# A change to a kernel

A Trainium2 kernel in raw Bass. Each change is traced through the code before it is run; then its result is given, and at the end why.

## The inputs

From the reference program:

~~~python
kernel_name = 'mk_prb_d1_jaxref_r4_ac90a2'
_drawn_inputs = setup_inputs
def setup_inputs(seed: int=0):
    np.random.seed(seed)
    _w = jnp.asarray
    def _L0_attn_setup():
        import jax, jax.numpy as jnp
        import numpy as np
        EMBED_DIM = 256
        NUM_HEADS = 16
        HEAD_DIM = EMBED_DIM // NUM_HEADS
        B, T = (2, 512)
        key = jax.random.key(seed)
        ks = jax.random.split(key, 7)
        s = 0.02
        return {'x': jax.random.normal(ks[0], (B, T, EMBED_DIM), dtype=jnp.float32), 'Wq': jax.random.normal(ks[1], (EMBED_DIM, EMBED_DIM), dtype=jnp.float32) * s, 'bq': jax.random.normal(ks[2], (EMBED_DIM,), dtype=jnp.float32) * s, 'Wkv': jax.random.normal(ks[3], (2 * HEAD_DIM, EMBED_DIM), dtype=jnp.float32) * s, 'bkv': jax.random.normal(ks[4], (2 * HEAD_DIM,), dtype=jnp.float32) * s, 'Wo': jax.random.normal(ks[5], (EMBED_DIM, EMBED_DIM), dtype=jnp.float32) * s, 'bo': jax.random.normal(ks[6], (EMBED_DIM,), dtype=jnp.float32) * s}
    _L0_attn_in = _L0_attn_setup()
    def _L0_ffn_setup():
        import jax, jax.numpy as jnp
        import numpy as np
        from jax import lax
        TOP_K = 1
        key = jax.random.key(seed)
        ks = jax.random.split(key, 9)
        B, N, C = (4, 512, 256)
        E, L, R = (6, 100, 16)
        return {'feats': jax.random.normal(ks[0], (B, N, C), jnp.float32), 'A': jax.random.normal(ks[1], (E, L, R), jnp.float32) * 0.05, 'B': jax.random.normal(ks[2], (E, R, C), jnp.float32) * 0.05, 'w_gate': jax.random.normal(ks[3], (C, E), jnp.float32) * 0.02, 'wt_w': jax.random.normal(ks[4], (C, C), jnp.float32) * (1.0 / np.sqrt(C)), 'wt_b': jax.random.normal(ks[5], (C,), jnp.float32) * 0.01, 'wd_w': jax.random.normal(ks[6], (C, C), jnp.float32) * (1.0 / np.sqrt(C)), 'wd_b': jax.random.normal(ks[7], (C,), jnp.float32) * 0.01, 'scale': jnp.full((1,), 0.001, jnp.float32)}
    _L0_ffn_in = _L0_ffn_setup()
    _d = {'L0_attn_x': _L0_attn_in['x'], 'L0_attn_Wq': _L0_attn_in['Wq'], 'L0_attn_bq': _L0_attn_in['bq'], 'L0_attn_Wkv': _L0_attn_in['Wkv'], 'L0_attn_bkv': _L0_attn_in['bkv'], 'L0_attn_Wo': _L0_attn_in['Wo'], 'L0_attn_bo': _L0_attn_in['bo'], 'L0_ffn_A': _L0_ffn_in['A'], 'L0_ffn_B': _L0_ffn_in['B'], 'L0_ffn_w_gate': _L0_ffn_in['w_gate'], 'L0_ffn_wt_w': _L0_ffn_in['wt_w'], 'L0_ffn_wt_b': _L0_ffn_in['wt_b'], 'L0_ffn_wd_w': _L0_ffn_in['wd_w'], 'L0_ffn_wd_b': _L0_ffn_in['wd_b'], 'L0_ffn_scale': _L0_ffn_in['scale']}
    _x0 = _d['L0_attn_x']
    _d['L0_attn_x'] = jax.random.normal(jax.random.fold_in(jax.random.key(seed), 1), (16, 512, 256), dtype=_x0.dtype)
    del _x0
    return _d
def setup_inputs(seed=0):
    import zlib
    import numpy as np
    out = dict(_drawn_inputs(seed))
    spreads = {}
    factors = {'L0_attn_Wq': 8.0,
     'L0_attn_bq': 8.0,
     'L0_attn_Wkv': 8.0,
     'L0_attn_bkv': 8.0,
     'L0_attn_Wo': 8.0,
     'L0_attn_bo': 5.436,
     'L0_ffn_A': 8.0,
     'L0_ffn_B': 8.0,
     'L0_ffn_w_gate': 8.0,
     'L0_ffn_wt_w': 8.0,
     'L0_ffn_wt_b': 8.0,
     'L0_ffn_wd_w': 8.0,
     'L0_ffn_wd_b': 8.0}
    for name, (base, spread) in spreads.items():
        noise = np.random.default_rng([zlib.crc32(name.encode()), seed]).standard_normal(out[name].shape)
        drawn = base * np.exp(spread * noise) if base else spread * noise
        out[name] = jnp.asarray(drawn.astype(out[name].dtype))
    for name, factor in factors.items():
        out[name] = (out[name] * factor).astype(out[name].dtype)
    return out
~~~

## The kernel

This version passes the check below. Parts that the changes do not touch are left out, as marked.

~~~python
from contextlib import ExitStack
import concourse.bass as bass
from concourse import mybir
F32 = mybir.dt.float32
F16 = mybir.dt.float16
BF16 = mybir.dt.bfloat16
I32 = mybir.dt.int32
ALU = mybir.AluOpType
ACT = mybir.ActivationFunctionType
AX = mybir.AxisListType.X
XY = mybir.AxisListType.XY
NB = 16
T = 512
C = 256
H = 16
D = 16
NE = 6
NL = 100
NR = 16
ER = NE * NR
U0, K0, V0, WC = C, C + ER, C + ER + D, C + ER + D + 32
UKW = ER + D
LN_EPS = 1e-5
F32_EPS = 1.1920928955078125e-07
N1, N2 = 4, 3
PR = 12
LB = 44
LV = 12
NT = 64 * NB
SLOT = {
# ... lines 31 to 39 left out
    "o0": 131, "fo0": 131.6, "o1": 163, "fo1": 163.6, "st0": 165.2, "o2": 179, "fo2": 179.6, "o3": 183,
    "fo3": 183.6, "st1": 185.2,
}
FIRST = {
    "residual": -42, "q10": -52, "qe10": -51.4, "q11": -51, "qe11": -50.4, "qs1": -49.2, "qw1": -46.2,
    "qread": -38, "p": 1.2, "pte": 1.8, "a": 5.2, "mm": 5.8, "d0": 9.2, "dexp0": 9.8,
    "d1": 13.2, "dexp1": 13.8, "guard0": 14.8, "dlog0": 20.2, "radd0": 21.8,
}
LAST = {
    "o0": 125, "fo0": 125.6, "o1": 126, "fo1": 126.6, "st0": 127, "o2": 127.2, "fo2": 127.8, "o3": 128.2,
    "fo3": 128.8, "st1": 129,
}
SETUP = {
    "rng": -88, "rg": -87, "two": -86.5, "bs": -86, "scl": -85.5, "alpha": -60, "bw0": -34, "bwe0": -33.4,
    "bw1": -33.8, "bwe1": -33.3, "w2": -25, "w2e": -24.4,
}
HALF = {"ms": 1.3, "mt": 3.2, "mte": 3.8, "md": 4.4}
QUARTER = {"ot": 63.3, "ow": 64.2}
PARTH = {"lr": 66.2, "or": 66.3, "rec": 68.8, "lw": 69.4, "rb": 72.2, "on": 75.2}
PE_NAMES = ("ab", "pv", "rg", "bs", "bw0", "bw1", "w2", "xt0", "xt1", "uk0", "uk1", "q00", "q01", "q10",
            "q11", "vg", "vt", "mk", "s", "p", "a", "d0", "d1", "d2", "d3", "mt", "o0", "o1", "o2", "o3")
ACT_NAMES = ("root", "alpha", "bwe0", "bwe1", "w2e", "xte0", "xte1", "vge", "vte", "mke", "sexp", "pte", "dexp0",
             "dexp1", "dexp2", "dexp3", "dlog0", "dlog1", "mte", "ex", "ot")
DVE_NAMES = ("rng", "two", "scl", "stats0", "stats1", "stats2", "stats3", "aggr", "var", "refine", "uke0",
             "uke1", "qe00", "qe01", "qe10", "qe11", "gate", "smax", "ssum", "mm", "mx", "rec", "fo0", "fo1", "fo2",
             "fo3")
POOL_NAMES = ("refine", "norm", "residual", "ks", "qs0", "qs1", "mask", "utm", "snorm", "guard0", "guard1", "radd0",
              "radd1", "ms", "on")
SP_NAMES = ("load", "kd", "qw0", "qw1", "qread", "md", "ow", "lr", "or", "lw", "rb", "st0", "st1")
def slots():
    at = {}
    def put(name, slot, key):
        at.setdefault(name, {})[round(100 * slot)] = key
    for b in range(NB):
        special = FIRST if b == 0 else LAST if b == NB - 1 else {}
        for name, slot in SLOT.items():
            put(name, 64 * b + special.get(name, slot), b)
    for name, slot in SETUP.items():
        put(name, slot, 0)
    for n in range(NT + LB):
        put("ab", n - n % 2 + 0.02 * (n % 2), n)
    for n in range(NT):
        put("mx", n + 0.5, n)
        put("ex", n + LB + 0.5, n)
    for v in range(NT // 4):
        put("pv", 4 * (v + LV) + 1, v)
    for g in range(2 * NB):
        for name, slot in HALF.items():
            put(name, 32 * g + 32 + slot, g)
    for g in range(4 * NB):
        for name, slot in QUARTER.items():
            put(name, 16 * g + slot, g)
        if g % 2:
            for name, slot in PARTH.items():
                put(name, 16 * g + slot, g // 2)
    return at
class Engine:
    def __init__(self, e):
        self.e, self.seen = e, {}
    def wait_ge(self, sem, value):
        if value > self.seen.get(id(sem), 0):
            self.seen[id(sem)] = value
            self.e.wait_ge(sem, value)
def build(nc, x, wcat, wqT, woT, wtT, wtb, bq, bkv, bo, wdb, As, Am, scale, out):
    ctx = ExitStack()
    with ctx:
        def sb(name, shape, dt=F32):
            return ctx.enter_context(nc.sbuf_tensor(name, shape, dt))
        def ps(name):
            return ctx.enter_context(nc.psum_tensor(name, [128, 512], F32))
        sems = {}
        def S(name):
            if name not in sems:
                sems[name] = ctx.enter_context(nc.semaphore("s_" + name))
            return sems[name]
        X = sb("X", [128, 2, 4, C])
        XN = sb("XN", [128, 2, 4, C])
# ... lines 117 to 131 left out
        UK = sb("UK", [128, T])
        KS = sb("KS", [128, 2, T], F16)
        K16 = sb("K16", [128, 3, T], F16)
        VGs = sb("VGs", [128, 128])
        VK = sb("VK", [128, 3, 4, 32])
        G = sb("G", [128, 4, NE])
        UTm = sb("UTm", [128, T])
        mk = sb("mk", [128, 4, ER], BF16)
# ... lines 140 to 151 left out
        PT = sb("PT", [128, T])
# ... lines 153 to 155 left out
        P = sb("P", [128, PR, T])
        M = sb("M", [128, 2, 2, H])
        Ms = sb("Ms", [128, 2, H])
        M2 = sb("M2", [128, 2, 2, H], F16)
        MT = sb("MT", [64, 2, 128], F16)
        OTr = sb("OTr", [128, 2, T])
        Lc = sb("Lc", [128, 32])
        Rc = sb("Rc", [128, 32])
        Rb = sb("Rb", [128, T])
        Op = sb("Op", [128, T])
        On = sb("On", [128, 2, 2, T])
        OUT = sb("OUT", [128, 4, C])
        wc = sb("wc", [128, 2, WC])
        wq = sb("wq", [128, 2, C])
        wo = sb("wo", [128, 2, C])
        wt = sb("wt", [128, 2, C])
        BW = sb("BW", [128, 2, ER + 1])
        W2 = sb("W2", [128, C])
        As_s = sb("As_s", [ER, NL])
        Am_s = sb("Am_s", [128, ER + 1])
        bq_s = sb("bq_s", [128, 2])
        bk_s = sb("bk_s", [128, D])
# ... lines 178 to 181 left out
        idf = sb("idf", [128, 128])
# ... lines 183 to 195 left out
        qd = nc.dram_tensor("q_pieces", (2, 2, H, D, T), F16, kind="Internal").ap()
        od = nc.dram_tensor("o_parts", (2, 2, 8, 2, D, T), F32, kind="Internal").ap()
        ld = nc.dram_tensor("l_parts", (4, 8 * T), F32, kind="Internal").ap()
        def bc(ap, n):
            return ap.unsqueeze(len(ap.shape)).to_broadcast(list(ap.shape) + [n])
        at = slots()
        def due(name, n):
            return at[name].get(n)
        def ticks(*names):
            return sorted({n for name in names for n in at[name]})
        FREED1 = {
            "ab": lambda t: (S("mx"), t + 1), "s": lambda b: (S("sd"), b + 1),
            "uk0": lambda b: (S("uke"), 2 * b + 1), "uk1": lambda b: (S("uke"), 2 * b + 2),
            "q00": lambda b: (S("qe0"), 2 * b + 1), "q01": lambda b: (S("qe0"), 2 * b + 2),
            "q10": lambda b: (S("qe1"), 2 * b + 1), "q11": lambda b: (S("qe1"), 2 * b + 2),
            "a": lambda b: (S("mm"), b + 1), "rg": lambda b: (S("two"), 1), "bs": lambda b: (S("scl"), 1),
            "o0": lambda b: (S("fo"), 4 * b + 1), "o1": lambda b: (S("fo"), 4 * b + 2),
            "o2": lambda b: (S("fo"), 4 * b + 3), "o3": lambda b: (S("fo"), 4 * b + 4),
            "d0": lambda b: (S("cx"), 4 * b + 1), "d1": lambda b: (S("cx"), 4 * b + 2),
            "d2": lambda b: (S("cx"), 4 * b + 3), "d3": lambda b: (S("cx"), 4 * b + 4),
        }
        FREED2 = {
            "ab": lambda t: (S("e"), t - LB + 1), "xt0": lambda b: (S("xte"), 2 * b + 1),
            "xt1": lambda b: (S("xte"), 2 * b + 2), "vg": lambda b: (S("vge"), b + 1),
            "vt": lambda b: (S("gt"), b + 1), "mk": lambda b: (S("mke"), b + 1), "p": lambda b: (S("pte"), b + 1),
            "mt": lambda g: (S("mte"), g + 1), "bw0": lambda b: (S("bwe"), 1), "bw1": lambda b: (S("bwe"), 2),
            "w2": lambda b: (S("w2e"), 1),
        }
        def turns(freed, first, last):
            return sorted((n, name, key) for name in freed for n, key in at[name].items()
                          if name != "ab" or first <= key < last)
        TURNS = (turns(FREED1, 0, NT), turns(FREED2, LB, NT + LB))
        TURN = tuple({(name, key): k for k, (_, name, key) in enumerate(t)} for t in TURNS)
        def bank1(name, key):
            return R1[TURN[0][name, key] % N1]
        def bank2(name, key):
            return R2[TURN[1][name, key] % N2]
        def before1(name, key):
            k = TURN[0][name, key] - N1
            return FREED1[TURNS[0][k][1]](TURNS[0][k][2]) if k >= 0 else (S("id"), 0)
        def before2(name, key):
            k = TURN[1][name, key] - N2
            return FREED2[TURNS[1][k][1]](TURNS[1][k][2]) if k >= 0 else (S("id"), 0)
        block = ctx.enter_context(nc.Block())
        @block.tensor
        def _(e):
            w = Engine(e)
            for n in ticks(*PE_NAMES):
                if (t := due("ab", n)) is not None:
                    u = t - LB
                    if t < NT:
                        b = t // 64
                        if t == 0:
                            w.wait_ge(S("qf"), 96)
                        if t == 16 or t and t % 64 == 0:
                            w.wait_ge(S(f"qr_{b % 2}"), 96 * (b // 2 + 1))
                        if t % 64 == 0:
                            w.wait_ge(S("kd"), 96 * (b + 1))
                        w.wait_ge(*before1("ab", t))
                    if u >= 0:
                        if u % 32 == 0:
                            w.wait_ge(S(f"md_{u // 32 % 2}"), 32 * (u // 64 + 1))
                        w.wait_ge(*before2("ab", t))
                    if t < NT:
                        b, s, h, r = t // 64, t % 64 // 32, t % 32 // 2, 64 * (t % 2)
                        e.matmul(bank1("ab", t)[:, :], Q16[r:r + 48, b % 2, h, 128 * s:128 * s + 128],
                                 K16[r:r + 48, b % 3, :], start=True, stop=True).then_inc(S("a"))
                    if u >= 0:
                        b, g, i, j, r = u // 64, u % 64 // 16, u % 16 // 4, u % 4 // 2, 64 * (1 - u % 2)
                        hh = 2 * g + j
                        e.matmul(bank2("ab", t)[:, :], K16[r:r + 50, b % 3, 128 * i:128 * i + 128],
                                 Q16[r:r + 50, b % 2, :, 32 * hh:32 * hh + 32],
                                 start=True, stop=True).then_inc(S("b"))
                if (v := due("pv", n)) is not None:
                    b, i = v // 16, v % 4
                    w.wait_ge(S("e"), 4 * v + 4)
                    w.wait_ge(S("kv"), b + 1)
                    w.wait_ge(S("ones"), 5)
                    if i == 0:
                        w.wait_ge(S("ot"), v // 4)
                    for j in range(4):
                        p = 4 * v + 2 * (j % 2) + 1 - j // 2
                        mm = e.matmul(pO[32 * j:32 * j + 32, :], VK[:, b % 3, i, :], P[:, p % PR, :],
                                      start=(i == 0), stop=(i == 3))
                    mm.then_inc(S("pv"))
                if due("rg", n) is not None:
                    w.wait_ge(*before1("rg", 0))
                    w.wait_ge(S("id"), 6)
                    w.wait_ge(S("rng"), 1)
                    for k in range(2):
                        mm = e.transpose(bank1("rg", 0)[0:1, 128 * k:128 * k + 128], rng[:, k:k + 1], idf[:, :])
                    mm.then_inc(S("rg"))
                if due("bs", n) is not None:
                    w.wait_ge(*before1("bs", 0))
                    w.wait_ge(S("ones"), 5)
                    w.wait_ge(S("two"), 1)
                    e.matmul(bank1("bs", 0)[:, 0:3], one[:, :], fac[:, 0:3], start=True, stop=True).then_inc(S("bs"))
                for h in range(2):
                    if due(f"bw{h}", n) is not None:
                        w.wait_ge(*before2(f"bw{h}", 0))
                        w.wait_ge(S("wc"), 16)
                        w.wait_ge(S("wt"), 16)
# ... lines 298 to 369 left out
                if (b := due("a", n)) is not None:
                    w.wait_ge(*before1("a", b))
                    w.wait_ge(S("pte"), b + 1)
                    w.wait_ge(S("am"), 16)
                    e.matmul(bank1("a", b)[0:ER + 1, :], Am_s[0:NL, :], PT[0:NL, :],
                             start=True, stop=True).then_inc(S("ma"))
                for t in range(4):
                    if (b := due(f"d{t}", n)) is not None:
                        dst = bank1(f"d{t}", b)[:, 0:C]
                        w.wait_ge(*before1(f"d{t}", b))
                        w.wait_ge(S("xte"), 2 * b + 2)
                        w.wait_ge(S("mm"), b + 1)
                        w.wait_ge(S("w2e"), 1)
                        w.wait_ge(S("wdb"), 16)
                        for c in range(2):
                            e.matmul(dst, xT[:, b % 2, c, 128 * t:128 * t + 128], wc[:, c, 0:C],
                                     start=(c == 0), stop=False)
                        e.matmul(dst, MmT[0:ER + 2, 128 * t:128 * t + 128], W2[0:ER + 2, :],
                                 start=False, stop=True).then_inc(S("d"))
                if (g := due("mt", n)) is not None:
                    w.wait_ge(*before2("mt", g))
                    w.wait_ge(S("m2"), g + 1)
                    e.transpose(bank2("mt", g)[:, :].bitcast(F16)[0:64, 0:128],
                                M2[:, :, :, :].rearrange("p a k h -> p (a k h)"), idh[:, :]).then_inc(S("mt"))
                for t in range(4):
                    if (b := due(f"o{t}", n)) is not None:
                        w.wait_ge(*before1(f"o{t}", b))
                        w.wait_ge(S("on"), 2 * b + 2)
                        w.wait_ge(S("wo"), 64)
                        for part in range(2):
                            mm = e.matmul(bank1(f"o{t}", b)[:, 0:C], On[:, b % 2, part, 128 * t:128 * t + 128],
                                          wo[:, part, :], start=(part == 0), stop=(part == 1))
                        mm.then_inc(S("o"))
        @block.scalar
        def _(e):
            w = Engine(e)
            e.preload_act_table_set("natural_log_exp_and_others")
            alpha = e.alloc_register("alpha")
            for n in ticks(*ACT_NAMES):
                if (b := due("root", n)) is not None:
                    w.wait_ge(S("ve"), b + 1)
                    w.wait_ge(S("ry"), b)
                    e.activation(lv[:, :], ve[:, :], ACT.Ln).then_inc(S("lv"))
                    w.wait_ge(S("lv"), b + 1)
                    e.activation(y0[:, :], lv[:, :], ACT.Exp, scale=-0.5).then_inc(S("y0"))
                if due("alpha", n) is not None:
                    w.wait_ge(S("scl"), 1)
                    e.reg_load(alpha, scl[0:1, 2:3].bitcast(I32))
                for h in range(2):
                    if due(f"bwe{h}", n) is not None:
                        w.wait_ge(S("bw"), h + 1)
                        e.copy(BW[:, h, 0:ER], bank2(f"bw{h}", 0)[:, 0:ER]).then_inc(S("bwe"))
                if due("w2e", n) is not None:
                    w.wait_ge(S("w2"), 1)
                    e.copy(W2[0:ER + 1, :], bank2("w2", 0)[0:ER + 1, 0:C]).then_inc(S("w2e"))
                for c in range(2):
                    if (b := due(f"xte{c}", n)) is not None:
                        w.wait_ge(S("xt"), 2 * b + c + 1)
                        w.wait_ge(S("d"), 4 * (b - 1))
                        e.copy(xT[:, b % 2, c, :], bank2(f"xt{c}", b)[:, :]).then_inc(S("xte"))
                if (b := due("vge", n)) is not None:
                    w.wait_ge(S("vg"), b + 1)
                    w.wait_ge(S("vgb"), 64)
                    w.wait_ge(S("vt"), b)
# ... lines 434 to 442 left out
                if (b := due("mke", n)) is not None:
                    w.wait_ge(S("mkt"), b + 1)
                    w.wait_ge(S("mm"), b)
                    w.wait_ge(S("utm"), b)
                    e.copy(mkT[0:ER, :], bank2("mk", b)[0:ER, :].bitcast(BF16)[:, 0:T]).then_inc(S("mke"))
                if (b := due("sexp", n)) is not None:
                    w.wait_ge(S("sd"), b + 1)
                    w.wait_ge(S("en"), b)
                    e.activation(Es[:, :, :], Sd[:, :, :], ACT.Exp, scale=C ** -0.5).then_inc(S("es"))
                if (b := due("pte", n)) is not None:
                    w.wait_ge(S("pt"), b + 1)
                    w.wait_ge(S("ma"), b)
                    e.copy(PT[0:NL, :], bank2("p", b)[0:NL, :]).then_inc(S("pte"))
                for t in range(4):
                    if (b := due(f"dexp{t}", n)) is not None:
                        w.wait_ge(S("d"), 4 * b + t + 1)
                        w.wait_ge(S("scale"), 16)
                        w.wait_ge(S("lg"), 2 * (b - 1) + t // 2 + 1)
                        e.activation(Cx[:, t, :], bank1(f"d{t}", b)[:, 0:C], ACT.Exp,
                                     scale=sc_s[:, 0:1]).then_inc(S("cx"))
                for k in range(2):
                    if (b := due(f"dlog{k}", n)) is not None:
                        w.wait_ge(S("c1"), 2 * b + k + 1)
                        e.activation(Cz[:, 2 * k:2 * k + 2, :], Cx[:, 2 * k:2 * k + 2, :], ACT.Ln).then_inc(S("lg"))
                if (g := due("mte", n)) is not None:
                    w.wait_ge(S("mt"), g + 1)
                    if g >= 2:
                        w.wait_ge(S(f"md_{g % 2}"), 32 * (g // 2))
                    e.copy(MT[:, g % 2, :], bank2("mt", g)[0:64, :].bitcast(F16)[:, 0:128]).then_inc(S("mte"))
                if (u := due("ex", n)) is not None:
                    w.wait_ge(S("b"), u + 1)
                    if u >= PR:
                        w.wait_ge(S("pv"), (u - PR) // 4 + 1)
                    e.activation(P[:, u % PR, :], bank2("ab", u + LB)[:, :], ACT.Exp, scale=alpha).then_inc(S("e"))
                if (g := due("ot", n)) is not None:
                    w.wait_ge(S("pv"), 4 * g + 4)
                    if g >= 2:
                        w.wait_ge(S(f"ow_{g % 2}"), 16 * (g // 2))
                    e.copy(OTr[:, g % 2, :], pO[:, :]).then_inc(S("ot"))
        @block.vector
        def _(e):
            w = Engine(e)
            e.memset(Am_s[:, :], 1.0).then_inc(S("amd"))
# ... lines 486 to 494 left out
            for a in range(2):
                e.memset(K16[64 * a + 32:64 * a + 64, :, :], 2.0 ** 15).then_inc(S("kc"))
            for k in range(NE):
                e.memset(prio[:, k:k + 1], float(NE - k)).then_inc(S("prio"))
            for n in ticks(*DVE_NAMES):
                if due("rng", n) is not None:
                    w.wait_ge(S("wq"), 16)
                    e.tensor_reduce(wmx[:, 0:1], wq[:, :, :], XY, ALU.max,
                                    apply_absolute_value=True).then_inc(S("wm"))
                    w.wait_ge(S("bq"), 16)
                    e.tensor_reduce(bmx[:, 0:1], bq_s[:, :], AX, ALU.max, apply_absolute_value=True).then_inc(S("wm"))
                    w.wait_ge(S("wc"), 16)
                    e.tensor_reduce(wmx[:, 1:2], wc[:, :, K0:K0 + D], XY, ALU.max,
# ... lines 508 to 579 left out
                if (b := due("gate", n)) is not None:
# ... lines 581 to 591 left out
                    w.wait_ge(S("mk"), b)
                    e.tensor_tensor(oh[:, :, :], gw[:, :, :], bc(gm2[:, :], NE), ALU.is_equal).then_inc(S("oh"))
                if (b := due("smax", n)) is not None:
                    s4 = bank1("s", b)[:, 0:4 * NL].rearrange("p (i l) -> p i l", l=NL)
# ... lines 596 to 598 left out
                    w.wait_ge(S("es"), b)
                    e.tensor_tensor(Sd[:, :, :], s4, bc(smx[:, :], NL), ALU.subtract).then_inc(S("sd"))
                if (b := due("ssum", n)) is not None:
                    w.wait_ge(S("es"), b + 1)
                    e.tensor_reduce(sL[:, :], Es[:, :, :], AX, ALU.add).then_inc(S("sl"))
                    w.wait_ge(S("sl"), b + 1)
                    w.wait_ge(S("en"), b)
                    e.reciprocal(sR[:, :], sL[:, :]).then_inc(S("sr"))
                if (b := due("mm", n)) is not None:
                    w.wait_ge(S("ma"), b + 1)
# ... lines 609 to 611 left out
                    e.tensor_tensor(MmT[0:ER + 1, :], bank1("a", b)[0:ER + 1, :], mkT[0:ER + 1, :],
                                    ALU.mult).then_inc(S("mm"))
                if (t := due("mx", n)) is not None:
                    w.wait_ge(S("a"), t + 1)
                    w.wait_ge(S("m2"), t // 32 - 1)
                    e.tensor_reduce(M[:, t // 32 % 2, t % 2, t % 32 // 2:t % 32 // 2 + 1], bank1("ab", t)[:, :], AX,
                                    ALU.max, negate=True).then_inc(S("mx"))
                if (nh := due("rec", n)) is not None:
                    w.wait_ge(S("lr"), 16 * (nh + 1))
                    w.wait_ge(S("lw"), 16 * nh)
                    e.reciprocal(Rc[:, :], Lc[:, :]).then_inc(S("rec"))
                for t in range(4):
                    if (b := due(f"fo{t}", n)) is not None:
                        w.wait_ge(S("o"), 4 * b + t + 1)
                        w.wait_ge(S("r2"), 2 * b + t // 2 + 1)
                        w.wait_ge(S(f"st_{t // 2}"), 16 * b)
                        e.tensor_tensor(OUT[:, t, :], bank1(f"o{t}", b)[:, 0:C], Rs[:, b % 5, t, :],
                                        ALU.add).then_inc(S("fo"))
        @block.gpsimd
        def _(e):
            w = Engine(e)
            e.memset(idf[:, :], 0.0).then_inc(S("id"))
            e.memset(idb[:, :], 0.0).then_inc(S("id"))
            e.memset(idh[:, :], 0.0).then_inc(S("id"))
            w.wait_ge(S("id"), 3)
            for m in (idf, idh, idb):
                e.affine_select(out=m[:, :], in_=m[:, :], compare_op=ALU.not_equal, fill=1.0, base=0,
                                pattern=[[-1, 128]], channel_multiplier=1).then_inc(S("id"))
            for n in ticks(*POOL_NAMES):
                if (b := due("refine", n)):
                    w.wait_ge(S("y0"), b + 1)
                    e.tensor_tensor(y2[:, :], y0[:, :], y0[:, :], ALU.mult).then_inc(S("y2"))
                    w.wait_ge(S("y2"), b + 1)
                    e.tensor_tensor(y3[:, :], y2[:, :], ve[:, :], ALU.mult).then_inc(S("y3"))
                    w.wait_ge(S("y3"), b + 1)
                    e.tensor_scalar(y4[:, :], y3[:, :], -0.5, 1.5, ALU.mult, ALU.add).then_inc(S("y4"))
                    w.wait_ge(S("y4"), b + 1)
                    e.tensor_tensor(rstd[:, :], y4[:, :], y0[:, :], ALU.mult).then_inc(S("ry"))
                if (b := due("norm", n)) is not None:
                    w.wait_ge(S("mvd"), b + 1)
                    e.tensor_scalar(nmu[:, :], mv[:, :, 0], -1.0, None, ALU.mult).then_inc(S("nm"))
                    w.wait_ge(S("nm"), b + 1)
                    w.wait_ge(S("ry"), b + 1)
                    w.wait_ge(S("xt"), 2 * (b - 1))
                    w.wait_ge(S("r0"), b - 1)
                    for i in range(4):
                        e.tensor_scalar(XN[:, b % 2, i, :], X[:, b % 2, i, :], nmu[:, i:i + 1], rstd[:, i:i + 1],
                                        ALU.add, ALU.mult).then_inc(S("xn"))
                if (b := due("residual", n)) is not None:
                    w.wait_ge(S("xn"), 4 * b + 4)
# ... lines 662 to 716 left out
                if (nh := due("on", n)) is not None:
# ... lines 718 to 720 left out
                    e.tensor_tensor(On[:, nh // 2 % 2, nh % 2, :].rearrange("p (t h) -> p h t", h=H),
                                    Op[:, :].rearrange("p (h t) -> p h t", h=H),
                                    Rb[:, :].rearrange("p (h t) -> p h t", h=H), ALU.mult).then_inc(S("on"))
        @block.sync
        def _(e):
# ... lines 726 to 729 left out
            e.dma_start(bq_s[:, :], bq.rearrange("(c p) -> p c", p=128),
                        allow_slow_non_contiguous=True).then_inc(S("bq"), 16)
            e.dma_start(bk_s[:, :], bkv[0:D].partition_broadcast(128)).then_inc(S("bk"), 16)
            w.wait_ge(S("b0"), 2)
            e.dma_start(ukb[96:112, :], bkv[0:D].rearrange("(p a) -> p a", a=1),
                        allow_slow_non_contiguous=True).then_inc(S("ukb"), 16)
            for i in range(4):
                e.dma_start(vgb[32 * i:32 * i + D, :], bkv[D:2 * D].rearrange("(p a) -> p a", a=1),
                            allow_slow_non_contiguous=True).then_inc(S("vgb"), 16)
            e.dma_start(wt[:, :, :], wtT.rearrange("(c p) n -> p c n", p=128)).then_inc(S("wt"), 16)
            e.dma_start(BW[:, :, ER], wtb.rearrange("(c p) -> p c", p=128),
                        allow_slow_non_contiguous=True).then_inc(S("wtb"), 16)
            e.dma_start(bo_s[:, :], bo.partition_broadcast(128)).then_inc(S("bo"), 16)
            e.dma_start(sc_s[:, :], scale.partition_broadcast(128)).then_inc(S("scale"), 16)
            e.dma_start(As_s[:, :], As).then_inc(S("As"), 16)
            e.dma_start(W2[ER + 1:ER + 2, :], wdb.rearrange("(a n) -> a n", a=1)).then_inc(S("wdb"), 16)
            for k in range(4):
                e.dma_start(wo[32 * k:32 * k + 32, :, :],
                            woT.rearrange("(a c w r) n -> a w r c n", a=2, c=2, w=2)[k % 2, k // 2]).then_inc(S("wo"), 16)
            w.wait_ge(S("am0"), 1)
            e.dma_start(Am_s[1:NL, 0:ER], Am[1:NL, :]).then_inc(S("am"), 16)
            for n in ticks(*SP_NAMES):
                if (b := due("load", n)):
                    w.wait_ge(S("xn"), 4 * (b - 1))
                    w.wait_ge(S("r0"), b - 1)
                    e.dma_start(X[:, b % 2, :, :],
                                x[b].rearrange("(i p) c -> p i c", p=128)).then_inc(S(f"x_{b % 2}"), 16)
                if (b := due("kd", n)) is not None:
                    w.wait_ge(S("kl"), b + 1)
                    w.wait_ge(S("kc"), 2)
                    w.wait_ge(S("b"), 64 * (b - 2))
                    for k, piece in enumerate((0, 0, 1)):
                        for a in range(2):
                            p = 64 * a + 16 * k
                            e.dma_start(K16[p:p + 16, b % 3, :], KS[96:112, piece, :]).then_inc(S("kd"), 16)
                for g in range(2):
                    if (b := due(f"qw{g}", n)) is not None:
# ... lines 767 to 790 left out
                if (g := due("ow", n)) is not None:
                    b, part = g // 4, g % 4 // 2
                    w.wait_ge(S("ot"), g + 1)
                    w.wait_ge(S("or"), 16 * (2 * (b - 2) + part + 1))
                    w.wait_ge(S("lr"), 16 * (2 * (b - 2) + part + 1))
                    e.dma_start(od[b % 2, part, 4 * (g % 2):4 * (g % 2) + 4].rearrange("j s r t -> (j s r) t"),
                                OTr[:, g % 2, :]).then_inc(S(f"ow_{g % 2}"), 16)
                if (nh := due("lr", n)) is not None:
                    w.wait_ge(S("ow_0"), 16 * (nh + 1))
# ... lines 800 to 803 left out
                if (nh := due("or", n)) is not None:
                    w.wait_ge(S("on"), nh)
                    e.dma_start(Op[:, :], od[nh // 2 % 2, nh % 2, :, 0]).then_inc(S("or"), 16)
                if (nh := due("lw", n)) is not None:
                    w.wait_ge(S("rec"), nh + 1)
                    w.wait_ge(S("rb"), 16 * (nh - 3))
                    e.dma_start(ld[nh % 4].rearrange("(p n) -> p n", n=32), Rc[:, :]).then_inc(S("lw"), 16)
                if (nh := due("rb", n)) is not None:
                    w.wait_ge(S("lw"), 16 * (nh + 1))
                    w.wait_ge(S("on"), nh)
                    e.dma_start(Rb[:, :], ld[nh % 4].rearrange("(j t) -> j t", t=T).unsqueeze(1)
                                .to_broadcast([8, D, T])).then_inc(S("rb"), 16)
                for k in range(2):
                    if (b := due(f"st{k}", n)) is not None:
                        w.wait_ge(S("fo"), 4 * b + 2 * k + 2)
                        e.dma_start(out[b, 256 * k:256 * k + 256, :].rearrange("(i p) c -> p i c", p=128),
                                    OUT[:, 2 * k:2 * k + 2, :]).then_inc(S(f"st_{k}"), 16)
            for k in range(2):
                w.wait_ge(S(f"st_{k}"), 16 * NB)
                w.wait_ge(S(f"qr_{k}"), 96 * (NB // 2))
                w.wait_ge(S(f"ow_{k}"), 16 * 2 * NB)
def kernel(**inputs):
    import numpy as np
    import concourse.bacc as bacc
    from concourse.bass_utils import run_bass_kernel_spmd
    a = {k: np.asarray(v) for k, v in inputs.items()}
    AA, BB, Wkv = a["L0_ffn_A"], a["L0_ffn_B"], a["L0_attn_Wkv"]
    arrays = {
        "x": a["L0_attn_x"],
        "wcat": np.concatenate([a["L0_ffn_wd_w"].T, BB.reshape(ER, C).T, Wkv.T, a["L0_ffn_w_gate"],
                                np.zeros((C, WC - V0 - D - NE), Wkv.dtype)], axis=1),
        "wqT": a["L0_attn_Wq"].T,
        "woT": a["L0_attn_Wo"].T,
        "wtT": a["L0_ffn_wt_w"].T,
        "wtb": a["L0_ffn_wt_b"],
        "bq": a["L0_attn_bq"],
        "bkv": a["L0_attn_bkv"],
        "bo": a["L0_attn_bo"],
        "wdb": a["L0_ffn_wd_b"],
        "As": AA.transpose(0, 2, 1).reshape(ER, NL),
        "Am": AA.transpose(1, 0, 2).reshape(NL, ER),
        "scale": a["L0_ffn_scale"],
    }
    nc = bacc.Bacc("TRN2", target_bir_lowering=False, num_devices=1)
    args, feed = [], {}
    for name, v in arrays.items():
        v = np.ascontiguousarray(v)
        feed[f"in_{name}"] = v
        args.append(nc.dram_tensor(f"in_{name}", v.shape, mybir.dt.from_np(v.dtype), kind="ExternalInput").ap())
    o = nc.dram_tensor("out_0", (NB, T, C), F32, kind="ExternalOutput").ap()
    build(nc, *args, o)
    r = run_bass_kernel_spmd(nc, [feed], core_ids=[0])
    return r.results[0]["out_0"]
~~~

## The check

Each version is built for the chip and then run in the instruction-level simulator with its race detector on. The run must end, and the outputs must be finite and agree with the reference within bounds. A version can fail by a data race, a semaphore race, a deadlock, NaN or inf, wrong values, a read of memory that it has not written, or a refusal by the build. The simulator fills memory that was never written with NaN and refuses most reads of bytes that still belong to an earlier tile.

## Change 1, to the kernel above

~~~diff
--- before.py
+++ after.py
@@ -46,8 +46,14 @@
     "d1": 13.2, "dexp1": 13.8, "guard0": 14.8, "dlog0": 20.2, "radd0": 21.8,
 }
 LAST = {
-    "o0": 125, "fo0": 125.6, "o1": 126, "fo1": 126.6, "st0": 127, "o2": 127.2, "fo2": 127.8, "o3": 128.2,
+    "o0": 108.2, "o1": 108.4, "o2": 108.6, "o3": 108.8, "fo0": 125.6, "fo1": 126.6, "st0": 127, "fo2": 127.8,
     "fo3": 128.8, "st1": 129,
+}
+LAST_BUT_ONE = {"o2": 167, "fo2": 167.6, "o3": 171, "fo3": 171.6, "st1": 172.2}
+TAIL = {
+    "sl0": 100.4, "sl1": 115, "nl00": 101.1, "nl01": 101.2, "nl02": 101.3, "nl03": 101.4, "nl10": 115.5, "nl11": 115.6,
+    "nl12": 115.7, "nl13": 115.8, "oa0": 109.2, "oa1": 109.4, "oa2": 109.6, "oa3": 109.8, "ob0": 125, "ob1": 126,
+    "ob2": 127.2, "ob3": 128.2,
 }
 SETUP = {
     "rng": -88, "rg": -87, "two": -86.5, "bs": -86, "scl": -85.5, "alpha": -60, "bw0": -34, "bwe0": -33.4,
@@ -57,12 +63,13 @@
 QUARTER = {"ot": 63.3, "ow": 64.2}
 PARTH = {"lr": 66.2, "or": 66.3, "rec": 68.8, "lw": 69.4, "rb": 72.2, "on": 75.2}
 PE_NAMES = ("ab", "pv", "rg", "bs", "bw0", "bw1", "w2", "xt0", "xt1", "uk0", "uk1", "q00", "q01", "q10",
-            "q11", "vg", "vt", "mk", "s", "p", "a", "d0", "d1", "d2", "d3", "mt", "o0", "o1", "o2", "o3")
+            "q11", "vg", "vt", "mk", "s", "p", "a", "d0", "d1", "d2", "d3", "mt", "o0", "o1", "o2", "o3", "sl0", "sl1",
+            "oa0", "oa1", "oa2", "oa3", "ob0", "ob1", "ob2", "ob3")
 ACT_NAMES = ("root", "alpha", "bwe0", "bwe1", "w2e", "xte0", "xte1", "vge", "vte", "mke", "sexp", "pte", "dexp0",
              "dexp1", "dexp2", "dexp3", "dlog0", "dlog1", "mte", "ex", "ot")
 DVE_NAMES = ("rng", "two", "scl", "stats0", "stats1", "stats2", "stats3", "aggr", "var", "refine", "uke0",
              "uke1", "qe00", "qe01", "qe10", "qe11", "gate", "smax", "ssum", "mm", "mx", "rec", "fo0", "fo1", "fo2",
-             "fo3")
+             "fo3", "nl00", "nl01", "nl02", "nl03", "nl10", "nl11", "nl12", "nl13")
 POOL_NAMES = ("refine", "norm", "residual", "ks", "qs0", "qs1", "mask", "utm", "snorm", "guard0", "guard1", "radd0",
               "radd1", "ms", "on")
 SP_NAMES = ("load", "kd", "qw0", "qw1", "qread", "md", "ow", "lr", "or", "lw", "rb", "st0", "st1")
@@ -71,27 +78,32 @@
     def put(name, slot, key):
         at.setdefault(name, {})[round(100 * slot)] = key
     for b in range(NB):
-        special = FIRST if b == 0 else LAST if b == NB - 1 else {}
+        special = FIRST if b == 0 else LAST_BUT_ONE if b == NB - 2 else LAST if b == NB - 1 else {}
         for name, slot in SLOT.items():
             put(name, 64 * b + special.get(name, slot), b)
     for name, slot in SETUP.items():
         put(name, slot, 0)
+    for name, slot in TAIL.items():
+        put(name, 64 * (NB - 1) + slot, NB - 1)
     for n in range(NT + LB):
         put("ab", n - n % 2 + 0.02 * (n % 2), n)
+        if n >= NT and n % 2:
+            put("bd", n - n % 2 + 0.02, n)
     for n in range(NT):
         put("mx", n + 0.5, n)
         put("ex", n + LB + 0.5, n)
     for v in range(NT // 4):
-        put("pv", 4 * (v + LV) + 1, v)
+        put("pv", 4 * (v + LV + (v + LV >= NT // 4)) + 1, v)
     for g in range(2 * NB):
         for name, slot in HALF.items():
             put(name, 32 * g + 32 + slot, g)
     for g in range(4 * NB):
         for name, slot in QUARTER.items():
-            put(name, 16 * g + slot, g)
-        if g % 2:
+            if name == "ot" or g < 4 * NB - 2:
+                put(name, 16 * g + slot + 4 * (g >= 4 * NB - 4), g)
+        if g % 2 and g < 4 * NB - 2:
             for name, slot in PARTH.items():
-                put(name, 16 * g + slot, g // 2)
+                put(name, 16 * g + slot + 4 * (g >= 4 * NB - 4), g // 2)
     return at
 class Engine:
     def __init__(self, e):
@@ -165,6 +177,10 @@
         Op = sb("Op", [128, T])
         On = sb("On", [128, 2, 2, T])
         OUT = sb("OUT", [128, 4, C])
+        pick = sb("pick", [128, 4, 32])
+        RL = sb("RL", [128, 2, 4, H, 8])
+        OnL = sb("OnL", [128, 2, T])
+        woL = sb("woL", [128, 2, C])
         wc = sb("wc", [128, 2, WC])
         wq = sb("wq", [128, 2, C])
         wo = sb("wo", [128, 2, C])
@@ -213,23 +229,28 @@
             "o2": lambda b: (S("fo"), 4 * b + 3), "o3": lambda b: (S("fo"), 4 * b + 4),
             "d0": lambda b: (S("cx"), 4 * b + 1), "d1": lambda b: (S("cx"), 4 * b + 2),
             "d2": lambda b: (S("cx"), 4 * b + 3), "d3": lambda b: (S("cx"), 4 * b + 4),
+            "bd": lambda t: (S("e"), t - LB + 1), "sl0": lambda b: (S("rl"), 4),
         }
         FREED2 = {
             "ab": lambda t: (S("e"), t - LB + 1), "xt0": lambda b: (S("xte"), 2 * b + 1),
             "xt1": lambda b: (S("xte"), 2 * b + 2), "vg": lambda b: (S("vge"), b + 1),
             "vt": lambda b: (S("gt"), b + 1), "mk": lambda b: (S("mke"), b + 1), "p": lambda b: (S("pte"), b + 1),
             "mt": lambda g: (S("mte"), g + 1), "bw0": lambda b: (S("bwe"), 1), "bw1": lambda b: (S("bwe"), 2),
-            "w2": lambda b: (S("w2e"), 1),
+            "w2": lambda b: (S("w2e"), 1), "sl1": lambda b: (S("rl"), 8),
         }
         def turns(freed, first, last):
             return sorted((n, name, key) for name in freed for n, key in at[name].items()
-                          if name != "ab" or first <= key < last)
+                          if name != "ab" or first <= key < last and key not in at["bd"].values())
         TURNS = (turns(FREED1, 0, NT), turns(FREED2, LB, NT + LB))
         TURN = tuple({(name, key): k for k, (_, name, key) in enumerate(t)} for t in TURNS)
         def bank1(name, key):
             return R1[TURN[0][name, key] % N1]
         def bank2(name, key):
             return R2[TURN[1][name, key] % N2]
+        def bankB(t):
+            return bank1("bd", t) if ("bd", t) in TURN[0] else bank2("ab", t)
+        def beforeB(t):
+            return before1("bd", t) if ("bd", t) in TURN[0] else before2("ab", t)
         def before1(name, key):
             k = TURN[0][name, key] - N1
             return FREED1[TURNS[0][k][1]](TURNS[0][k][2]) if k >= 0 else (S("id"), 0)
@@ -255,7 +276,7 @@
                     if u >= 0:
                         if u % 32 == 0:
                             w.wait_ge(S(f"md_{u // 32 % 2}"), 32 * (u // 64 + 1))
-                        w.wait_ge(*before2("ab", t))
+                        w.wait_ge(*beforeB(t))
                     if t < NT:
                         b, s, h, r = t // 64, t % 64 // 32, t % 32 // 2, 64 * (t % 2)
                         e.matmul(bank1("ab", t)[:, :], Q16[r:r + 48, b % 2, h, 128 * s:128 * s + 128],
@@ -263,7 +284,7 @@
                     if u >= 0:
                         b, g, i, j, r = u // 64, u % 64 // 16, u % 16 // 4, u % 4 // 2, 64 * (1 - u % 2)
                         hh = 2 * g + j
-                        e.matmul(bank2("ab", t)[:, :], K16[r:r + 50, b % 3, 128 * i:128 * i + 128],
+                        e.matmul(bankB(t)[:, :], K16[r:r + 50, b % 3, 128 * i:128 * i + 128],
                                  Q16[r:r + 50, b % 2, :, 32 * hh:32 * hh + 32],
                                  start=True, stop=True).then_inc(S("b"))
                 if (v := due("pv", n)) is not None:
@@ -393,13 +414,31 @@
                                 M2[:, :, :, :].rearrange("p a k h -> p (a k h)"), idh[:, :]).then_inc(S("mt"))
                 for t in range(4):
                     if (b := due(f"o{t}", n)) is not None:
+                        parts = 2 if b < NB - 1 else 1
                         w.wait_ge(*before1(f"o{t}", b))
-                        w.wait_ge(S("on"), 2 * b + 2)
+                        w.wait_ge(S("on"), 2 * b + parts)
                         w.wait_ge(S("wo"), 64)
-                        for part in range(2):
+                        for part in range(parts):
                             mm = e.matmul(bank1(f"o{t}", b)[:, 0:C], On[:, b % 2, part, 128 * t:128 * t + 128],
                                           wo[:, part, :], start=(part == 0), stop=(part == 1))
-                        mm.then_inc(S("o"))
+                        if parts == 2:
+                            mm.then_inc(S("o"))
+                for k in range(2):
+                    if (b := due(f"sl{k}", n)) is not None:
+                        w.wait_ge(*(before1, before2)[k](f"sl{k}", b))
+                        w.wait_ge(S("pk"), 1)
+                        w.wait_ge(S("ot"), 4 * b + 3 + k)
+                        e.matmul((bank1, bank2)[k](f"sl{k}", b)[:, :], pick[:, :, :].rearrange("p j r -> p (j r)"), OTr[:, k, :],
+                                 start=True, stop=True).then_inc(S("sl"))
+                for k, name in enumerate(("oa", "ob")):
+                    for t in range(4):
+                        if (b := due(f"{name}{t}", n)) is not None:
+                            w.wait_ge(S("woL"), 128)
+                            w.wait_ge(S("nl"), 4 * k + t + 1)
+                            mm = e.matmul(bank1(f"o{t}", b)[:, 0:C], OnL[:, k, 128 * t:128 * t + 128], woL[:, k, :],
+                                          start=False, stop=(k == 1))
+                            if k == 1:
+                                mm.then_inc(S("o"))
         @block.scalar
         def _(e):
             w = Engine(e)
@@ -473,7 +512,7 @@
                     w.wait_ge(S("b"), u + 1)
                     if u >= PR:
                         w.wait_ge(S("pv"), (u - PR) // 4 + 1)
-                    e.activation(P[:, u % PR, :], bank2("ab", u + LB)[:, :], ACT.Exp, scale=alpha).then_inc(S("e"))
+                    e.activation(P[:, u % PR, :], bankB(u + LB)[:, :], ACT.Exp, scale=alpha).then_inc(S("e"))
                 if (g := due("ot", n)) is not None:
                     w.wait_ge(S("pv"), 4 * g + 4)
                     if g >= 2:
@@ -620,6 +659,16 @@
                     w.wait_ge(S("lr"), 16 * (nh + 1))
                     w.wait_ge(S("lw"), 16 * nh)
                     e.reciprocal(Rc[:, :], Lc[:, :]).then_inc(S("rec"))
+                for k in range(2):
+                    for t in range(4):
+                        if (b := due(f"nl{k}{t}", n)) is not None:
+                            sums = (bank1, bank2)[k](f"sl{k}", b)[:, :].rearrange("p (h t) -> p h t", h=H)[:, :, 8 * t:8 * t + 8]
+                            w.wait_ge(S("sl"), k + 1)
+                            e.reciprocal(RL[:, k, t, :, :], sums).then_inc(S("rl"))
+                            w.wait_ge(S("rl"), 4 * k + t + 1)
+                            e.tensor_tensor(OnL[:, k, 128 * t:128 * t + 128].rearrange("p (t h) -> p h t", h=H),
+                                            OTr[:, k, :].rearrange("p (h t) -> p h t", h=H)[:, :, 8 * t:8 * t + 8],
+                                            RL[:, k, t, :, :], ALU.mult).then_inc(S("nl"))
                 for t in range(4):
                     if (b := due(f"fo{t}", n)) is not None:
                         w.wait_ge(S("o"), 4 * b + t + 1)
@@ -637,6 +686,9 @@
             for m in (idf, idh, idb):
                 e.affine_select(out=m[:, :], in_=m[:, :], compare_op=ALU.not_equal, fill=1.0, base=0,
                                 pattern=[[-1, 128]], channel_multiplier=1).then_inc(S("id"))
+            e.memset(woL[:, :, :], 0.0).then_inc(S("wo0"))
+            w.wait_ge(S("id"), 6)
+            e.tensor_copy(pick[:, :, :], bc(idf[:, :].rearrange("p (j r) -> p j r", r=32)[:, :, D], 32)).then_inc(S("pk"))
             for n in ticks(*POOL_NAMES):
                 if (b := due("refine", n)):
                     w.wait_ge(S("y0"), b + 1)
@@ -746,6 +798,11 @@
             for k in range(4):
                 e.dma_start(wo[32 * k:32 * k + 32, :, :],
                             woT.rearrange("(a c w r) n -> a w r c n", a=2, c=2, w=2)[k % 2, k // 2]).then_inc(S("wo"), 16)
+            w.wait_ge(S("wo0"), 1)
+            for k in range(2):
+                for j in range(4):
+                    e.dma_start(woL[32 * j:32 * j + D, k, :], woT.rearrange("(a c w m r) n -> c w a m r n", a=2, c=2, w=2, m=2)
+                                [1, k, j // 2, j % 2]).then_inc(S("woL"), 16)
             w.wait_ge(S("am0"), 1)
             e.dma_start(Am_s[1:NL, 0:ER], Am[1:NL, :]).then_inc(S("am"), 16)
             for n in ticks(*SP_NAMES):
@@ -821,7 +878,7 @@
             for k in range(2):
                 w.wait_ge(S(f"st_{k}"), 16 * NB)
                 w.wait_ge(S(f"qr_{k}"), 96 * (NB // 2))
-                w.wait_ge(S(f"ow_{k}"), 16 * 2 * NB)
+                w.wait_ge(S(f"ow_{k}"), 16 * (2 * NB - 1))
 def kernel(**inputs):
     import numpy as np
     import concourse.bacc as bacc
~~~

### Trace

1. Hunks in order.
   - `LAST` moves `o0`..`o3` to 108.2..108.8. `LAST_BUT_ONE` and `TAIL` are new.
   - The name tuples gain `sl`, `oa`, `ob`, `nl`.
   - `slots()` adds `bd` (odd t >= 1024), shifts late `pv` and `ot` by 4, and drops `ow` and `PARTH` for g = 62, 63.
   - SBUF adds `pick`, `RL`, `OnL`, `woL`.
   - `FREED1` gains `bd` and `sl0`, `FREED2` gains `sl1`; `bankB` and `beforeB` are new.
   - PE: `ab` uses `bankB`; `o` is split for b = 15; `sl`, `oa`, `ob` are added with semaphores `sl`, `pk`, `nl`, `woL`.
   - ACT: `ex` reads `bankB`.
   - DVE: `nl` blocks with `sl`, `rl`, `nl`.
   - Pool: `woL` memset and `pick` copy. SP: eight `woL` loads, and a last `ow` count of 16 * 31.

2. Late `pv` and `ot` (slots below are relative to 960). v = 243 sits at 4*255+1 = 1021 and v = 244 at 4*257+1 = 1029. `ot` g = 60 sits at 960+63.3+4 = 1027.3 and needs pv 244, which v = 243 gives. v = 244 waits ot >= 61, met by g = 60. v = 255 is at 113 and `ot` g = 63 at 115.3. `ex` u = 1023 at 107.5 waits pv >= 253, met by v = 252 at 101. These waits form no cycle.

3. Dropped `ow`. g = 0, 2, .., 60 gives 31 increments on `ow_0`, and odd g to 61 gives 31 on `ow_1`. `ot` g = 62 and 63 wait 16 * 31 and the final wait asks 16 * (32 - 1) = 496. `on` ends at nh = 30, so its count is 31; `o` for b = 15 waits 2*15 + 1 = 31. The counts agree.

4. R1 ring near the end: bd 96.02, bd 98.02, `o1` of b = 14 at 99, bd 100.02, `sl0` 100.4, bd 102.02, `o2` 103, bd 104.02, bd 106.02, `o3` 107, then `o0`..`o3` of b = 15. With N1 = 4, bd 106.02 (t = 1067) takes the bank of `sl0` and waits rl >= 4. `o0`..`o3` take four different banks, waiting fo >= 59, e >= 1022, e >= 1024, fo >= 60. Could the half-open sums of `o0`..`o3` share a bank? No: four consecutive turns are four banks, each opened by its own `start=True`. Slots in the omitted lines of `SLOT` are not visible.

5. R2: even t remain there, and `sl1` follows t = 1062, 1064, 1066, so it waits for the `ex` of t = 1062, e >= 1019. Odd t from 1025 go through `bankB` in both PE and ACT, with `FREED1["bd"]` waiting `e`. This agrees.

6. `pick`: idf column 32j+16 is copied over 32 columns, after `w.wait_ge(S("id"), 6)`. The product therefore puts OTr row 32j+16 on all 32 rows of group j. Pool reads and writes SBUF only, so the operand is legal. That row 16 holds the sums rests on omitted `lr` and `VK` lines.

7. `woL`: the memset increments `wo0`; SP waits 1, then loads eight blocks, 8 * 16 = 128, which PE waits for. Row a*128 + c*64 + w*32 + m*16 + r with c = 1, w = k, a = j//2, m = j%2 equals what `wo` gives for `Op` partition 16*(4*(g%2)+j)+r. Rows 16..31 of each group stay zero. The layout is right. `OnL` column (8t + t8)*16 + h also matches the `On` layout, and `RL[:, k, t]` is [128, 16, 8] like `sums`.

8. The new DVE wait for the sums. PE ends with `start=True, stop=True).then_inc(S("sl"))`, and DVE has `w.wait_ge(S("sl"), k + 1)` before `e.reciprocal(RL[:, k, t, :, :], sums)`. Is `sl` a fresh semaphore? `S(name)` returns `sems[name]` if it exists. The `ssum` block has `e.tensor_reduce(sL[:, :], Es[:, :, :], AX, ALU.add).then_inc(S("sl"))` and `w.wait_ge(S("sl"), b + 1)`. The name is taken.

9. Values by hand. First trip of `ssum`: `sl` reaches 1 and DVE waits 1. Trip b = 7: 8. Trip b = 15: 16, with a DVE wait of 16. That trip feeds sample 15's second branch (`sr`, then `p`, `a`, `mm`, `d0`..`d3`), whose slots are partly omitted; even if b = 15 were later, b = 14 has already raised `sl` to 15 and `Engine.seen` to 15. At nl00 the wait asks 1, and `Engine.wait_ge` emits only `if value > self.seen.get(id(sem), 0)`. 1 is not above 15, so no instruction is emitted. For k = 1 the wait asks 2, which is likewise dropped. Even an emitted wait would be met by the old count.

10. Does anything else hold nl00 behind `sl0`? DVE's previous printed neighbour is `fo1` of b = 14 at 99.6, waiting o >= 58, which PE reaches at slot 99, ahead of `sl0` at 100.4 in PE's stream. No later wait precedes the reciprocal at 101.1. `w.wait_ge(S("rl"), 4 * k + t + 1)` concerns DVE's own result. So the read of the `sl0` bank is unordered with the PE matmul that writes it. The same bank was used by bd 96.02 (t = 1057), so stale scores can be there. The multiply's read of `OTr[:, 0, :]` also loses its only link to ACT's `ot` g = 62, because that link ran through PE's increment. For k = 1 at 115.5 the same holds, with `ot` at 115.3 and `sl1` waiting for it.

11. Does the shared count upset `ssum` itself? PE's increment at `sl0` comes in the tail, after PE's `d` matmuls of b = 15 in the likely slot order, whose `mm` chain depends on that `ssum`. A count made up from both engines is then not what satisfies an `ssum` wait. The harm is the missing order, not a mixed wait. The Trainium skill's PSUM page says a TensorE write and a VectorE access to one bank and quadrant at once is a collision that hardware does not arbitrate, so the pair is a memory conflict.

12. Remaining places. `oa` and `ob` wait `nl` t+1 and 5+t. `o` is incremented only with `ob`, giving 61..64 for `fo0`..`fo3`. `st_0` and `st_1` of b = 14 fall at 101.2 and 108.2, before `fo0` at 125.6. No hang appears here.

13. Weighing. Ring order, counts and weight layout close. The reused name `sl` removes the only wait between the sum matmuls and the DVE reads of their banks and of `OTr`. This is present on every schedule, so an unordered-access report should come before any comparison of the stale values it could produce. The forecast is a data race on the `sl0` bank or on `OTr`.

Verdict before the run: it fails with a data race (chance of passing: 4 in 100).

### Result

The version failed with a data race.

~~~text
PsumBankConflict: PSUM bank conflict (core 0): DVE READ(pA3) and the earlier Activation READ(pA3) both use PSUM bank 3, partitions 0-31, and nothing orders them: the earlier instruction is Activation instruction #1367 and engine DVE is only synchronized with Activation instructions through #1363.
Prior Instruction I-9910 : ACT Activation wait:S[s_b]>=1014 out=[dt.float32@P_set+2560:[[6144, 128], [1, 512]]] in=[dt.float32@pA3_set:[[512, 128], [1, 512]], 0, R[Activation_alpha], 0] func=ActivationFunctionType.Exp  update:S[s_e]++1
[cut]
~~~

## Trying a fix

Steps 8 to 10 found this fault: `sl` already counts `ssum`. The cut message's `s_b>=1014` marks the `ex` of t = 1057, whose bank `pA3` passes to `sl0`; with the wait dropped, DVE knows Activation only through #1363. Both new uses need their own semaphore.

~~~diff
--- before.py
+++ after.py
@@ -430,5 +430,5 @@
                         w.wait_ge(S("ot"), 4 * b + 3 + k)
                         e.matmul((bank1, bank2)[k](f"sl{k}", b)[:, :], pick[:, :, :].rearrange("p j r -> p (j r)"), OTr[:, k, :],
-                                 start=True, stop=True).then_inc(S("sl"))
+                                 start=True, stop=True).then_inc(S("tsum"))
                 for k, name in enumerate(("oa", "ob")):
                     for t in range(4):
@@ -664,5 +664,5 @@
                         if (b := due(f"nl{k}{t}", n)) is not None:
                             sums = (bank1, bank2)[k](f"sl{k}", b)[:, :].rearrange("p (h t) -> p h t", h=H)[:, :, 8 * t:8 * t + 8]
-                            w.wait_ge(S("sl"), k + 1)
+                            w.wait_ge(S("tsum"), k + 1)
                             e.reciprocal(RL[:, k, t, :, :], sums).then_inc(S("rl"))
                             w.wait_ge(S("rl"), 4 * k + t + 1)
~~~

`tsum` starts at zero and only the two PE matmuls raise it, so DVE's waits for 1 and 2 are emitted. PE has by then waited for e >= 1014 and for `ot`, which orders the bank and `OTr`. `ssum` keeps `sl` alone. One more semaphore is used. The real wait forms no visible cycle: `sl0` needs only `ex` and `ot` work that precedes it. Left-out slots and sum rows remain a risk. Chance of passing: 85 in 100.

The patched version passed the check.

The pass confirms that a count of its own for the tail sums cures the fault; the patched version was not run on a chip. It adds only the order the change meant to have and gives nothing up. One word of the forecast is too narrow: `sl0` needs "only `ex` and `ot` work", but `w.wait_ge(S("pk"), 1)` also holds it, for Pool's setup copy. No second place to mend shows.

## Why change 1 failed

The deciding rule is in the code: `S(name)` returns the existing object, and `if value > self.seen.get(id(sem), 0)` emits nothing for a value already seen. Before the change sample 15's sums went through DMA, and `rec` read them behind `w.wait_ge(S("lr"), 16 * (nh + 1))`, a count of its own.

A chip could be harmed (not run). The Trainium skill's PSUM page says ScalarE and VectorE reads of one bank and quadrant at the same time collide. The sums could also be read before they are written.

The trace in hindsight. The forecast was right. Steps 8 to 10 decided it: the reused `sl`, the dropped wait, and the `bd` of t = 1057 as previous user of the bank. The message names that Activation read as the other party; step 10 stressed "unordered with the PE matmul that writes it", which is also true.

Step 2 is false in "slots below are relative to 960": 1021, 1029 and 1027.3 are absolute, while 113, 107.5, 101 and 115.3 are relative. Its waits stand.

Steps 4 and 11 lean on left-out `SLOT` lines; the message's bank agrees with step 4 on `sl0`. Step 11's "likely slot order" is not settled by the failure, and the separate count removes the question. The pass of the patched version clears the ring, the `woL` layout and the dropped `ow` counts in the simulator.

To carry over. When a change adds a semaphore through a lookup by name, search every engine's code for that name. If it is in use, compare the new wait's value with the count already reached and with the value the wrapper has already seen. Check too that each new increment is ordered after the older waits on that name, or after the increments that those waits count.
